# A change to a kernel

A Trainium2 kernel in raw Bass. Each change is traced through the code before it is run; then its result is given, and at the end why.

## The inputs

From the reference program:

~~~python
kernel_name = 'mk_decoder_postln_d2_seqx_r8_69ee01'
~~~

The reference program's inputs, by name, type and shape:

~~~text
x: float32 [32, 128, 128]
ctx_1024: float32 [32, 128, 128]
L0_attn_ln1_g: float32 [128]
L0_attn_ln1_b: float32 [128]
L0_attn_Wqkv: float32 [128, 384]
L0_attn_bqkv: float32 [384]
L0_attn_Wo: float32 [128, 128]
L0_attn_bo: float32 [128]
L0_attn_ln2_g: float32 [128]
L0_attn_ln2_b: float32 [128]
L0_attn_W1: float32 [128, 512]
L0_attn_b1: float32 [512]
L0_attn_W2: float32 [512, 128]
L0_attn_b2: float32 [128]
L0_xattn_W_Q: float32 [16, 128, 8]
L0_xattn_W_K: float32 [16, 128, 8]
L0_xattn_W_V: float32 [16, 128, 8]
L0_xattn_g_w: float32 [128, 128]
L0_xattn_g_b: float32 [128]
L0_xattn_out_w: float32 [128, 128]
L0_xattn_out_b: float32 [128]
L0_ffn_norm1_w: float32 [128]
L0_ffn_norm2_w: float32 [128]
L0_ffn_wq: float32 [128, 128]
L0_ffn_wk: float32 [128, 128]
L0_ffn_wv: float32 [128, 128]
L0_ffn_wo: float32 [128, 128]
L0_ffn_router_w: float32 [128, 8]
L0_ffn_sh_gate: float32 [128, 256]
L0_ffn_sh_up: float32 [128, 256]
L0_ffn_sh_down: float32 [256, 128]
L0_ffn_e_gate: float32 [8, 128, 256]
L0_ffn_e_up: float32 [8, 128, 256]
L0_ffn_e_down: float32 [8, 256, 128]
L1_attn_inW_f: float32 [512, 128]
L1_attn_convW_f: float32 [256, 1, 4]
L1_attn_convB_f: float32 [256]
L1_attn_xpW_f: float32 [40, 256]
L1_attn_dtW_f: float32 [256, 8]
L1_attn_dtB_f: float32 [256]
L1_attn_Alog_f: float32 [256, 16]
L1_attn_Dp_f: float32 [256]
L1_attn_outW_f: float32 [128, 256]
L1_attn_inW_b: float32 [512, 128]
L1_attn_convW_b: float32 [256, 1, 4]
L1_attn_convB_b: float32 [256]
L1_attn_xpW_b: float32 [40, 256]
L1_attn_dtW_b: float32 [256, 8]
L1_attn_dtB_b: float32 [256]
L1_attn_Alog_b: float32 [256, 16]
L1_attn_Dp_b: float32 [256]
L1_attn_outW_b: float32 [128, 256]
L1_xattn_W_Q: float32 [128, 128]
L1_xattn_W_K: float32 [128, 128]
L1_xattn_W_V: float32 [128, 128]
L1_xattn_W_O: float32 [128, 128]
L1_ffn_w_gate: float32 [384, 128]
L1_ffn_w_up: float32 [384, 128]
L1_ffn_w_down: float32 [128, 384]
~~~

## The kernel

This version passes the check below. Parts that the changes do not touch are left out, as marked.

~~~python
from contextlib import ExitStack
import numpy as np
import concourse.bass as bass
from concourse import mybir
ALU = mybir.AluOpType
ACT = mybir.ActivationFunctionType
F32 = mybir.dt.float32
BF16 = mybir.dt.bfloat16
U32 = mybir.dt.uint32
AX_X = mybir.AxisListType.X
B, T, D = 32, 128, 128
G = 4
NG = B // G
GT = G * T
BANK = 512
H, HD = 16, D // 16
# ... lines 17 to 30 left out
    def sb(self, name, shape, dt=F32):
        return self.stack.enter_context(self.nc.sbuf_tensor(f"{self.stage}_{name}", shape, dt))
    def ps(self, name, shape, dt=F32):
        return self.stack.enter_context(self.nc.psum_tensor(f"{self.stage}_{name}", shape, dt))
    def sem(self, name):
        semaphore = self.nc.alloc_semaphore(f"{self.stage}_{name}")
        COUNTED.append(semaphore)
        return semaphore
class Ahead:
# ... lines 40 to 43 left out
    def bring(self, dst, src):
        self.loads.append((dst, src))
    def issue(self, sp):
        for dst, src in self.loads:
# ... lines 48 to 52 left out
class Steps:
    def __init__(self, engine, sem, base=0, per_loop=0):
        self.engine, self.sem, self.base, self.n, self.per_loop = engine, sem, base, 0, per_loop
# ... lines 56 to 58 left out
    def settle(self):
        self.engine.wait_ge(self.sem, self.base + self.n)
# ... lines 61 to 80 left out
def all_rows(vector, n=128):
    return bass.AP(vector.tensor, vector.offset, [[0, n]] + list(vector.ap))
# ... lines 83 to 86 left out
def repeat(ap, n):
    return bass.AP(ap.tensor, ap.offset, [ap.ap[0], [0, n]] + list(ap.ap[1:]))
class Norm:
# ... lines 90 to 127 left out
    def apply_on_scalar(self, nc, act, x, out, n, done):
        act.wait_ge(self.rstd_ready, n + 1)
        nc.scalar.activation(self.minus_mean[:], self.moments[:, :, 0], ACT.Copy, scale=-1.0).then_inc(self.shift_step, 1)
        act.wait_ge(self.shift_step, n * (G + 1) + 1)
        for b in range(G):
            nc.scalar.activation(x[:, b, :], x[:, b, :], ACT.Identity, bias=self.minus_mean[:, b:b + 1]).then_inc(self.shift_step, 1)
        act.wait_ge(self.shift_step, (n + 1) * (G + 1))
        for b in range(G):
            nc.scalar.activation(out(b), x[:, b, :], ACT.Copy, scale=self.rstd[:, b:b + 1]).then_inc(done, 1)
class Parts:
# ... lines 138 to 156 left out
    def put_first(self, nc, slot, qk):
        whole = qk.rearrange("p (n h d) -> p n h d", n=2, d=HD)
        some = lambda n: bn(whole[:, n, 0, 0:1], (HD, H), (0, 3), (1, HD))
        nc.scalar.copy(self.slots(slot, 0, 0, 3, 3), some(0)).then_inc(self.first_ready, 1)
        nc.scalar.copy(self.slots(slot, 1, 0, 1, 3), some(1)).then_inc(self.first_ready, 1)
# ... lines 162 to 171 left out
    def put_second(self, nc, slot):
        nc.scalar.copy(self.slots(slot, 0, 1, 3, 2), self.twice(0)).then_inc(self.second_ready, 1)
        nc.scalar.copy(self.slots(slot, 1, 3, 1, 2), self.twice(1)).then_inc(self.second_ready, 1)
# ... lines 175 to 187 left out
def all_steps(engine, before, step, after=2):
# ... lines 189 to 195 left out
def attention(nc, stage, x_all, y_all, c, p, rope):
    PAIRS, HALF, NS, SLOTS, RING, TOPS = H // 2, 64, 3, 6, 3, 4
    with ExitStack() as stack:
# ... lines 199 to 204 left out
        before = Norm(m, "before", rms=not rope)
# ... lines 206 to 239 left out
        prepared = m.sem("prepared")
        ones_ready = m.sem("ones_ready")
        xn_ready = m.sem("xn_ready")
        filled = [m.sem(f"filled{bank}") for bank in range(2)]
        taken = [m.sem(f"taken{bank}") for bank in range(2)]
# ... lines 245 to 269 left out
        PREPARED = 3
# ... lines 271 to 357 left out
        def _(pe):
            def fill(key, emit):
                bank, n = AT[key]
                if n > 0:
                    pe.wait_ge(taken[bank], n)
                emit(ps_r[:, bank, :]).then_inc(filled[bank], 1)
# ... lines 364 to 370 left out
            def project(name, n, which):
                if which == 0:
                    bank, at = AT[("x", n)]
                    pe.wait_ge(taken[bank], at + 1)
                    if n == 0:
                        pe.wait_ge(loaded, ALL_LOADED)
                fill((name, n), lambda dst: nc.tensor.matmul(dst, w_qk[:, which, :], xnT[:, n % RING, :], start=True, stop=True))
# ... lines 378 to 422 left out
            def values(b):
                slot = b // G % 2
                if b % G == 0:
                    bank, at = AT[("v", b // G)]
                    pe.wait_ge(taken[bank], at + 1)
# ... lines 428 to 444 left out
            def turn_top(b):
                pe.wait_ge(split_ready, b + 1)
                if b == 0:
                    pe.wait_ge(prepared, PREPARED)
# ... lines 449 to 456 left out
            def output(n):
                bank, at = AT[("a", n)]
                pe.wait_ge(taken[bank], at + 1)
# ... lines 460 to 492 left out
        def _(act):
            act.wait_ge(loaded, ALL_LOADED)
            def take(key, emit):
                bank, n = AT[key]
                act.wait_ge(filled[bank], n + 1)
                emit(ps_r[:, bank, :]).then_inc(taken[bank], 1)
            def copy_x(n):
                if n >= RING:
                    bank, at = AT[("v", n - RING)]
                    act.wait_ge(filled[bank], at + 1)
# ... lines 503 to 510 left out
            def split_first(n, which):
                if rope:
                    act.wait_ge(compact_ready[which], n + 1)
                else:
                    bank, at = AT[("qk"[which], n)]
                    act.wait_ge(taken[bank], at + 1)
                if n > 0:
                    act.wait_ge(written[which], 16 * 2 * n)
                nc.scalar.copy(split[:, which, 0, :], compact[:, which, :]).then_inc(first_ready[which], 1)
            def split_second(n, which):
                act.wait_ge(rest_ready[which], n + 1)
                nc.scalar.copy(split[:, which, 1, :], rest[:, which, :]).then_inc(second_ready[which], 1)
            def exponentiate(b, x):
                if x == 0 and b >= 2:
                    act.wait_ge(pv_ready, b - 1)
                for n, r in enumerate((1, 0)):
                    act.wait_ge(e_filled, 4 * b + 2 * x + n + 1)
                    nc.scalar.activation(e[:, b % 2, 2 * x + r, :, :].rearrange("p j t -> p (j t)"), ps_e[:, r, :, :].rearrange("p j t -> p (j t)"),
                                         ACT.Exp, scale=HD ** -0.5).then_inc(e_ready, 1)
            def copy_u(b):
# ... lines 531 to 533 left out
                nc.scalar.copy(attU[:, b % 2, :, :], ps_o[:].rearrange("p (k t) -> p k t", k=NK)).then_inc(attU_ready, 1)
# ... lines 535 to 538 left out
            def write_top(b):
                bank, at = AT[("t", b)]
                act.wait_ge(taken[bank], at + 1)
# ... lines 542 to 570 left out
        def _(pool):
            pool.memset(v_wide[:, :, :, :, HD + 1:QUAD], 0.0).then_inc(prepared, 1)
            pool.memset(v_wide[:, :, :, :, HD], 1.0).then_inc(prepared, 1)
            before.root(nc, pool, c, 0)
            pool.wait_ge(loaded, ALL_LOADED)
            def add_halves(n, which):
                for name in ("qk"[which], "qk"[which] + "r"):
                    bank, at = AT[(name, n)]
                    pool.wait_ge(taken[bank], at + 1)
# ... lines 580 to 586 left out
            def split_top(b):
                pool.wait_ge(top_ready, 4 * b + 4)
                if b >= 2:
                    bank, at = AT[("t", b - 2)]
                    pool.wait_ge(filled[bank], at + 1)
# ... lines 592 to 599 left out
            for s in range(FIRST, LAST + 1):
# ... lines 601 to 612 left out
                if rope and r == 3 and whole(n - LAG_O):
                    g = n - LAG_O
                    bank, at = AT[("o", g)]
                    pool.wait_ge(taken[bank], at + 1)
                    y = y_all[:, g * G:(g + 1) * G, :]
                    nc.gpsimd.tensor_tensor(y, y, repeat(b_o[:], G), ALU.add).then_inc(y_done, 1)
# ... lines 619 to 621 left out
        def _(dve):
            steps = Steps(dve, dve_steps)
            nc.vector.tensor_scalar(minus[:], c.ident[:], -1.0, None, ALU.mult).then_inc(prepared, 1)
            def norm(n, part):
# ... lines 626 to 630 left out
                else:
                    if n > 0:
                        bank, at = AT[("x", n - 1)]
                        dve.wait_ge(filled[bank], at + 1)
# ... lines 635 to 641 left out
            def turn_half(name, n, which, part):
# ... lines 643 to 645 left out
                dve.wait_ge(filled[bank], at + 1)
                lanes = lambda t: t.rearrange("p (g t) -> p g t", g=G)
                dst, table = ((straight, cosT), (turned, sinT))[part]
                nc.vector.scalar_tensor_tensor(out=lanes(dst[:, which, :]), in0=lanes(ps_r[:, bank, :]), scalar=b_qk[:, 2 * which + part:2 * which + part + 1],
                                               in1=repeat(table[:], G), op0=ALU.add, op1=ALU.mult).then_inc(taken[bank], 1)
            def copy_v(n):
# ... lines 652 to 654 left out
                dve.wait_ge(filled[bank], at + 1)
# ... lines 656 to 661 left out
                last.then_inc(taken[bank], 1)
            def divide(b):
                dve.wait_ge(turned_back, b + 1)
                if b >= 2 * G and b % G == 0:
                    bank, at = AT[("a", b // G - 2)]
                    dve.wait_ge(filled[bank], at + 1)
# ... lines 668 to 672 left out
            def add_x(n):
                bank, at = AT[("o", n)]
                dve.wait_ge(filled[bank], at + 1)
                rows = slice(n * G, (n + 1) * G)
                nc.vector.tensor_tensor(y_all[:, rows, :], ps_r[:, bank, :].rearrange("p (g d) -> p g d", g=G), x_all[:, rows, :], ALU.add).then_inc(taken[bank], 1)
# ... lines 678 to 707 left out
            dve.wait_ge(taken[bank], at + 1)
U = 2
def gelu_ffn(nc, stage, x_all, y_all, c, p):
    F = 4 * D
    KF = F // 128
    with ExitStack() as stack:
# ... lines 714 to 717 left out
        before = [Norm(m, f"before{u}") for u in range(U)]
        after = [Norm(m, f"after{u}") for u in range(U)]
# ... lines 720 to 774 left out
        def _(act):
            w.wait(act)
            def copy_turned(i):
                for u in range(U):
                    act.wait_ge(yn_turned, i * U + u + 1)
                    nc.scalar.activation(ynT[:, u, :], ps_a[:, u, :], ACT.Identity, bias=gain[:, 1:2], scale=gain[:, 0:1]).then_inc(ynT_ready, 1)
            def step(i, more):
                for u in range(U):
                    for k in range(KF):
                        act.wait_ge(h_ready, (i * U + u) * KF + k + 1)
                        nc.scalar.activation(hidden[:, u, k, :], ps_h[:, k, :], ACT.Gelu, bias=b1[:, k:k + 1]).then_inc(gelu_ready, 1)
# ... lines 786 to 790 left out
        def _(pool):
# ... lines 792 to 794 left out
            def step(i, more):
# ... lines 796 to 798 left out
                for u in range(U):
# ... lines 800 to 802 left out
                    nc.gpsimd.tensor_tensor(skip[:, u, :, :], skip[:, u, :, :], repeat(b2[:], G), ALU.add).then_inc(skip_ready, 1)
# ... lines 804 to 839 left out
def retention(nc, stage, x_all, ctx_dram, c, p):
    with ExitStack() as stack:
# ... lines 842 to 852 left out
        gate = m.sb("gate", [T, G, D])
# ... lines 854 to 861 left out
        after = Norm(m, "after")
        ps_s = m.ps("ps_s", [T, NJ, NK, T])
        ps_t = m.ps("ps_t", [T, 2, BANK])
# ... lines 865 to 973 left out
        def _(act):
            def step(i, b):
                if exists(i, b + 1):
                    for at, dst in enumerate((parts.qT, parts.kT)):
                        act.wait_ge(turn_filled, (i * G + b + 1) * 2 + at + 1)
                        nc.scalar.copy(dst[:, (b + 1) % 2, :, :], ps_t[:, at, :].bitcast(BF16)).then_inc(turn_taken, 1)
                    act.wait_ge(proj_taken, i * G + b + 2)
                    nc.scalar.activation(gate[:, (b + 1) % G, :], gate_in[:, (b + 1) % 2, :], ACT.Silu).then_inc(gate_ready, 1)
# ... lines 982 to 988 left out
                if exists(i, b - 1):
                    act.wait_ge(pv_ready, i * G + b)
                    nc.scalar.copy(retT[:], ps_o[:, 0, :]).then_inc(retT_ready, 1)
                if exists(i, b - 2) or exists(i, b + 3):
# ... lines 993 to 995 left out
                    nc.scalar.copy(inT[:, a0:a1, :], ps_a[:, a0 * T:a1 * T]).then_inc(turned_copied, 1)
# ... lines 997 to 1116 left out
def moe(nc, stage, x_all, y_all, c, p):
    E, F = 8, 256
    KF = F // 128
    ORDER = [E] + list(range(E))
    with ExitStack() as stack:
# ... lines 1122 to 1128 left out
        before = Norm(m, "before", rms=True)
        after = Norm(m, "after")
# ... lines 1131 to 1143 left out
        at = m.sb("at", [T, G, 2])
# ... lines 1145 to 1149 left out
        W, BLOCK = 3 * 3 * D, 32
# ... lines 1151 to 1262 left out
        def _(act):
            act.wait_ge(loaded, ALL_LOADED)
            def copy_turned(n):
                act.wait_ge(yn_turned, n + 1)
                nc.scalar.activation(ynT[:, n % 2, :], ps_a[:], ACT.Copy, scale=gain[:, 0:1]).then_inc(ynT_ready, 1)
# ... lines 1268 to 1467 left out
LOG1P_PAIRS = ((-2.3216868965700623, 0.43240693515853734), (-1.4247360163770746, 2.7021040781646755), (-0.08225193472242764, 3.257469309635712), (1.009357716033338, 1.1060625663063521))
class Fills:
    def __init__(self, base, bank=0):
        self.base, self.bank, self.n = base, bank, 0
    def next(self):
        self.n += 1
# ... lines 1474 to 1481 stand in the diff
    SLOTS = 4
    H_SLOTS = 8
    AHEAD = 2
    DIAG_AHEAD = 2
    HT = T // 2
    with ExitStack() as stack:
# ... lines 1488 to 1496 stand in the diff
        bc = m.sb("bc", [R + 2 * N, 2, 2, G // 2, T])
        c_rows = nc.dram_tensor(f"{stage}_c_rows", (2, N, 2, G // 2 * T), F32).ap()
        pre = m.sb("pre", [128, DT, GT])
        soft = m.sb("soft", [128, DT, GT])
        poly = m.sb("poly", [128, DT, GT])
        square = c.y_all[:].rearrange("p (k t g) d -> p k t (g d)", k=len(LOG1P_PAIRS), t=DT)
        centre = m.sb("centre", [128, len(LOG1P_PAIRS)])
# ... lines 1504 to 1516 left out
        after = Norm(m, "after")
        ps_b = m.ps("ps_b", [128, 2, 2, C2, G // 2, T])
        ps_y = m.ps("ps_y", [128, 2, GT])
        ps_t = m.ps("ps_t", [128, 2, BANK])
        prepared = m.sem("prepared")
# ... lines 1522 to 1527 stand in the diff
        act_steps = m.sem("act_steps")
        square_ready = m.sem("square_ready")
        silu_ready = m.sem("silu_ready")
# ... lines 1531 to 1540 left out
        g_ready = m.sem("g_ready")
        x_ready = m.sem("x_ready")
        dve_steps = m.sem("dve_steps")
# ... lines 1544 to 1552 stand in the diff
        def fillings(d, s, more):
            head = d == 0 or more
            n = (s == AT_OUT and d == 0)
            return n + head * (2 * (s == AT_BC) + (s in AT_DELTA) + (s in AT_DUT)) + more * ((s == AT_X and d == 0) + (s in AT_CONV) + (s in AT_Z))
        def fillings_before(d, s, more=True):
# ... lines 1558 to 1563 stand in the diff
            def write_rows(d, copied):
                sp.wait_ge(taken, copied)
                sp.dma_start(c_rows[d].rearrange("n o t -> n (o t)"), bc[R + N:R + 2 * N, d, :, :, :].rearrange("n o g t -> n (o g t)")).then_inc(c_written, 16)
            def spread_rows(d, chunk, written=None):
                for o in range(2):
                    if o == 1 and written is not None:
                        sp.wait_ge(c_written, written)
                    sp.dma_start(c_all[:, chunk % SLOTS, o, :, :, :].rearrange("p n g t -> p n (g t)"),
                                 all_rows(c_rows[d, chunk * C2:(chunk + 1) * C2, o, :])).then_inc(c_ready[chunk % SLOTS], 16)
            def group(i, more, first=False):
# ... lines 1574 to 1595 left out
        def _(pe):
            w.wait(pe)
            def fill(f, emit):
                seq, bank = f.next()
                pe.wait_ge(taken, seq + 1)
                emit(ps_t[:, bank, :]).then_inc(filled, 1)
                return seq
            def turn_x(f, n):
                def emit(dst):
                    for b in range(G):
# ... lines 1606 to 1623 stand in the diff
                        last = nc.tensor.matmul(dst[0:R + 2 * N, :], w_bc[:, d, t, :], u[:, d, t, :], start=(t == 0), stop=(t == DT - 1))
                    return last
                fill(f, emit)
            def half_of(src, d, t, at, odd):
                first = (at // 2 * 2 + odd) * T + at % 2 * HT
                return src[:, d, t, first:first + HT]
            def b_columns(f, d):
                def emit(dst):
                    for at in range(G):
                        for t in range(DT):
                            for odd in range(2):
                                last = nc.tensor.matmul(dst[odd * HT:(odd + 1) * HT, at * N:(at + 1) * N], half_of(u, d, t, at, odd), w_bc[:, d, t, R:R + N],
# ... lines 1636 to 1676 left out
            def output(f, n, part):
                bank = (f.bank + f.n) % 2
                if part == 0:
                    pe.wait_ge(g_ready, n * 2 + 2)
                    pe.wait_ge(taken, f.base + f.n + 1)
# ... lines 1682 to 1686 left out
                if part == 1:
                    f.next()
                    nc.tensor.matmul(ps_t[:, bank, :], twice[:], x_all[:, n * G:(n + 1) * G, :], start=False, stop=True, skip_group_check=True).then_inc(filled, 1)
            def copied(f):
                pe.wait_ge(taken, f.base + f.n + ALL_TAKEN)
            def group(i, more, first=False):
                f = Fills(i * PER + PRO, PRO)
                for d in range(2):
                    head = d == 0 or more
                    nd = 1 - d
# ... lines 1697 to 1703 stand in the diff
                            turn_x(f, i + 1)
                        if head:
                            if s == AT_BC:
# ... lines 1707 to 1709 left out
                            for t in range(DT):
                                if s == AT_DELTA[t]:
                                    if t == 0:
                                        copied(f)
                                    delta_in(f, nd, t)
                                if s == AT_DUT[t]:
                                    pe.wait_ge(du_ready, i * 2 + d + 2)
# ... lines 1717 to 1730 stand in the diff
                            output(f, i - 1, s - AT_OUT + 1)
                        if s % DT == 1 and not (first and d == 0 and s < LAG):
                            if s == LAG:
                                if not (first and d == 0):
# ... lines 1735 to 1737 left out
                            sum_states(q - LAG, (s - LAG) % S)
                    if not head:
                        sum_states(i * (2 * S) + d * S + S - DT, S - DT)
                return f
            f = Fills(0)
# ... lines 1743 to 1764 stand in the diff
            copied(f)
            b_rows(0, 0, 0, 0, spare=True)
            assert f.n == PRO
            group(0, True, first=True)
# ... lines 1769 to 1774 left out
        def _(act):
            w.wait(act)
            act.sem_inc(taken, ALL_TAKEN)
            act.wait_ge(prepared, PREPARED)
            def take(f, emit):
                seq, bank = f.next()
                act.wait_ge(filled, seq + 1)
                emit(ps_t[:, bank, :]).then_inc(taken, 1)
            def halve(f):
                take(f, lambda src: nc.scalar.activation(total[:], src.rearrange("p (g d) -> p g d", g=G), ACT.Copy, scale=0.5))
            def finish(n):
                after.apply_on_scalar(nc, act, total, lambda b: x_all[:, n * G + b, :], n, x_ready)
# ... lines 1787 to 1798 stand in the diff
                act.wait_ge(taken, f.base + f.n + ALL_TAKEN)
                nc.scalar.activation(uz[:, d, :, :], xz[:], ACT.Silu).then_inc(silu_ready, 1)
            def copy_bc(f, d):
                take(f, lambda src: nc.scalar.copy(bc[:, d, :, :, :], src[0:R + 2 * N, :].rearrange("n (g o t) -> n o g t", g=G // 2, o=2)))
            def copy_b(f, d):
                take(f, lambda src: nc.scalar.copy(b_col[:, d, :, :], src[:, 0:G * N].rearrange("p (g n) -> p g n", g=G)))
            def copy_du(f, d, t):
                take(f, lambda src: nc.scalar.copy(duT[:, d, t, :, :], src.rearrange("p (g d) -> p g d", g=G)))
            def softplus(f, steps, d, t, n):
# ... lines 1808 to 1810 left out
                if t == DT - 1:
                    act.wait_ge(taken, f.base + f.n + ALL_TAKEN)
# ... lines 1813 to 1817 left out
                    for k in range(len(LOG1P_PAIRS)):
                        nc.scalar.activation(square[:, k, :, :], soft[:], ACT.Square, bias=centre[:, k:k + 1]).then_inc(square_ready, 1)
# ... lines 1820 to 1827 left out
            def group(i, more, first=False):
                f = Fills(i * PER + PRO, PRO)
                steps = Steps(act, act_steps, i * 4 + 2, 4)
                for d in range(2):
                    head = d == 0 or more
                    nd = 1 - d
                    for s in range(S):
# ... lines 1835 to 1840 left out
                        if s == AT_X and d == 0 and more:
                            copy_x(f)
                        if head:
                            if s == AT_SILU:
                                if not (first and d == 0):
                                    act.wait_ge(g_ready, i * 2 + d)
                                silu(f, nd)
                            if s == AT_BC:
                                copy_bc(f, nd)
                                copy_b(f, nd)
                            for t in range(DT):
# ... lines 1852 to 1857 stand in the diff
                                if s == AT_CONV[t]:
                                    copy_u(f, d, t)
                                if s == AT_Z[t]:
# ... lines 1861 to 1863 left out
                        if s == AT_FINISH and d == 0 and not first:
                            finish(i - 1)
                return f
            f = Fills(0)
# ... lines 1868 to 1873 stand in the diff
            copy_bc(f, 0)
            copy_b(f, 0)
            nc.scalar.activation(a_neg[:], a_log[:], ACT.Exp).then_inc(pre_exp, 1)
            steps = Steps(act, act_steps)
            for t in range(DT):
# ... lines 1879 to 1884 stand in the diff
                copy_du(f, 0, t)
            act.wait_ge(delta_ready, 1)
            act.wait_ge(a_ready, 1)
            for q in range(AHEAD):
                exps(q, 0, q, spare=True)
            group(0, True, first=True)
            for i in range(1, NG - 1):
                group(i, True)
            f = group(NG - 1, False)
            halve(f)
            finish(NG - 1)
# ... lines 1896 to 1902 stand in the diff
            flat = lambda t: t.rearrange("p o n g t -> p (o n g t)")
            def spread_b(d, set_chunk):
                chunk = set_chunk % CH
# ... lines 1906 to 1911 left out
            def group(i, more, first=False):
                for d in range(2):
                    head = d == 0 or more
                    for s in range(S):
# ... lines 1916 to 1918 left out
                        if s % DT == 0:
                            ahead = s // DT + DIAG_AHEAD
                            if ahead == CH and head:
                                pool.wait_ge(taken, taken_by(i, fillings_before(d, AT_BC + 1, more)))
# ... lines 1923 to 1931 left out
            pool.wait_ge(prepared, PREPARED)
            pool.wait_ge(taken, 1 + 2 * DT + 2 + ALL_TAKEN)
# ... lines 1934 to 1936 left out
            group(0, True, first=True)
            for i in range(1, NG - 1):
                group(i, True)
            group(NG - 1, False)
            after.root(nc, pool, c, NG - 1)
# ... lines 1942 to 1949 stand in the diff
            dve.sem_inc(prepared, 1)
            for d in range(2):
                for t in range(DT):
# ... lines 1953 to 1960 stand in the diff
                    steps.then(nc.vector.scalar_tensor_tensor(out=poly[:], in0=square[:, k, :, :], scalar=LOG1P_PAIRS[k][1], in1=poly[:] if k else soft[:],
                                                              op0=ALU.add, op1=ALU.mult))
                    steps.settle()
# ... lines 1964 to 1971 left out
            def total_of(steps, n, copied):
                dve.wait_ge(taken, copied)
                after.take_moments(nc, steps, total[:])
            def group(i, more, steps, first=False):
                for d in range(2):
                    head = d == 0 or more
                    nd = 1 - d
                    for s in range(S):
                        q = i * (2 * S) + d * S + s
                        dve.wait_ge(b_ready, q + 1)
                        dve.wait_ge(decay_ready, q + 1)
                        if not (first and d == 0 and s < H_SLOTS):
                            dve.wait_ge(y_done, i * S + (d * S + s - H_SLOTS) // DT + 1)
                        row = lambda t: t.rearrange("p o n g t -> p (o n g t)")
                        nc.vector.tensor_tensor_scan(row(h[:, s % H_SLOTS, :, :, :, :]), row(decay[:, s % SLOTS, :, :, :, :]), row(ps_b[:, s % 2, :, :, :, :]), 0.0, ALU.mult, ALU.add).then_inc(h_ready, 1)
                        if s == AT_GATE and not (first and d == 0):
                            gating(nd, i * 2 + d - 1)
                        if head:
                            if s in AT_LOG:
# ... lines 1991 to 2005 stand in the diff
            assert steps.n == FIRST
            for i in range(1, NG - 1):
                steps = Steps(dve, dve_steps, i * per_loop + HEAD + FIRST - per_loop, per_loop)
# ... lines 2009 to 2013 left out
            total_of(steps, NG - 1, taken_by(NG - 1, fillings_before(1, S, False) + 1))
def cross_attention(nc, stage, x_all, ctx_dram, c, p):
# ... lines 2016 to 2021 left out
    with ExitStack() as stack:
# ... lines 2023 to 2029 left out
        xT = m.sb("xT", [D, GT])
# ... lines 2031 to 2040 left out
        after = Norm(m, "after")
        ps_s = m.ps("ps_s", [T, NJ, XK, N2])
        ps_t = m.ps("ps_t", [T, 2, BANK])
# ... lines 2044 to 2048 left out
        filled = m.sem("filled")
        taken = m.sem("taken")
# ... lines 2051 to 2069 left out
        ALL_TAKEN = 2
# ... lines 2071 to 2074 left out
        def _(sp):
# ... lines 2076 to 2078 left out
            for i in range(1, NG):
                sp.wait_ge(filled, (i - 1) * PER + 2)
                sp.dma_start(ctx[:], ctx_dram[:, i * G:(i + 1) * G, :]).then_inc(group_in, 16)
        @block.tensor
        def _(pe):
            def fill(seq, emit):
                pe.wait_ge(taken, seq + 1)
                emit(ps_t[:, seq % 2, :]).then_inc(filled, 1)
# ... lines 2087 to 2096 left out
            def project(i):
                pe.wait_ge(taken, i * PER + 2 + ALL_TAKEN)
                for o, (w, src) in enumerate(((w_q, xT), (w_q, xT), (w_k, ctxT), (w_k, ctxT))):
                    k = o % 2
                    fill(i * PER + 2 + o, lambda dst: nc.tensor.matmul(dst, w[:, k * XD:k * XD + T], src[:], start=True, stop=True))
            def values_in(i):
                if i >= 3:
                    pe.wait_ge(total_ready, i - 2)
                pe.wait_ge(taken, i * PER + 2 + ALL_TAKEN)
# ... lines 2106 to 2109 left out
            def scores(n):
                i, pair = n // PAIRS, n % PAIRS
                if pair == 0:
                    pe.wait_ge(taken, (i + 1) * PER + ALL_TAKEN)
# ... lines 2114 to 2178 left out
        def _(act):
            act.sem_inc(taken, ALL_TAKEN)
            def copy_out(seq, dst):
                act.wait_ge(filled, seq + 1)
                nc.scalar.copy(dst, ps_t[:, seq % 2, :]).then_inc(taken, 1)
            def exp(n):
                act.wait_ge(shifted, n + 1)
                nc.scalar.activation(e[:, n % E_SLOTS, :, :], e[:, n % E_SLOTS, :, :], ACT.Exp, scale=XD ** -0.5).then_inc(exp_ready, 1)
            def copy_attention(n):
                act.wait_ge(values_ready, n + 1)
                nc.scalar.copy(attT[:, n % PAIRS, :], ps_o[:, 0, :]).then_inc(att_ready, 1)
# ... lines 2190 to 2211 left out
        def _(pool):
# ... lines 2213 to 2221 left out
            def weigh(n):
                pool.wait_ge(inv_ready, n + 1)
                nc.gpsimd.tensor_tensor(e[:, n % E_SLOTS, :, :], e[:, n % E_SLOTS, :, :], repeat(inv[:, n % 2, :], XH), ALU.mult).then_inc(att_w_ready, 1)
# ... lines 2225 to 2233 left out
        def _(dve):
            steps = Steps(dve, dve_steps)
            def shift(n):
# ... lines 2237 to 2242 left out
                nc.vector.tensor_tensor(e[:, n % E_SLOTS, :, :], s, repeat(top[:, n % 2, :], XH), ALU.subtract).then_inc(shifted, 1)
# ... lines 2244 to 2267 left out
def quant_ffn(nc, stage, x_all, out_dram, c, p):
    F = 3 * 128
    KF = F // 128
# ... lines 2271 to 2273 left out
    with ExitStack() as stack:
# ... lines 2275 to 2280 left out
        scale = m.sb("scale", [128, 5])
# ... lines 2282 to 2289 left out
        gate = m.sb("gate", [128, NG, KF, GT])
# ... lines 2291 to 2295 left out
        after = [Norm(m, f"after{u}") for u in range(2)]
# ... lines 2297 to 2379 left out
        def _(act):
            act.wait_ge(w_turned, 1)
            nc.scalar.copy(w_T[:], ps_f[:, 0, :, 0:F]).then_inc(wT_ready, 1)
            def copy_x(n):
                act.wait_ge(xq_turned, n + 1)
                nc.scalar.copy(xqT[:, n % 2, :], ps_x[:, n % 2, :]).then_inc(xqT_ready, 1)
            def copy_ff(n):
                for w, dst in ((W_GATE, gate), (W_UP, up)):
                    for k in range(KF):
                        act.wait_ge(ff_ready, n * 2 * KF + w * KF + k + 1)
                        nc.scalar.copy(dst[:, n, k, :], ps_f[:, w, k, :]).then_inc(ff_taken, 1)
            def sigmoid(n):
# ... lines 2392 to 2397 left out
                nc.scalar.activation(s, s, ACT.Identity, bias=magic[:, 0:1], scale=65536.0).then_inc(sig_steps, 1)
                act.wait_ge(sig_steps, 2 * n + 2)
                nc.scalar.activation(s, s, ACT.Identity, bias=magic[:, 1:2]).then_inc(sig_ready, 1)
            def round_up(n):
                nc.scalar.activation(up_of(n), up_of(n), ACT.Identity, bias=magic[:, 0:1], scale=column_of(inv, A_UP)).then_inc(up_shifted, 1)
                act.wait_ge(up_shifted, n + 1)
                nc.scalar.activation(up_of(n), up_of(n), ACT.Identity, bias=magic[:, 1:2]).then_inc(up_ready, 1)
            def round_swish(n):
                nc.scalar.activation(gate_of(n), gate_of(n), ACT.Identity, bias=magic[:, 0:1], scale=inv_swish[:]).then_inc(swish_shifted, 1)
                act.wait_ge(swish_shifted, n + 1)
                nc.scalar.activation(gate_of(n), gate_of(n), ACT.Identity, bias=magic[:, 1:2]).then_inc(swish_rounded, 1)
            def round_hidden(n):
                if n >= 2:
                    act.wait_ge(down_ready, n - 1)
                nc.scalar.activation(hidden_of(n), gate_of(n), ACT.Identity, bias=magic[:, 0:1], scale=column_of(inv, A_OUT)).then_inc(hidden_shifted, 1)
                act.wait_ge(hidden_shifted, n + 1)
                nc.scalar.activation(hidden_of(n), hidden_of(n), ACT.Identity, bias=magic[:, 1:2]).then_inc(hidden_ready, 1)
# ... lines 2415 to 2441 left out
        def _(dve):
# ... lines 2443 to 2448 left out
            def round_x(n):
# ... lines 2450 to 2454 left out
                nc.vector.tensor_scalar(xq[:, n % 2, :, :], xq[:, n % 2, :, :], MAGIC, column_of(scale, A_X), ALU.subtract, ALU.mult).then_inc(xq_ready, 1)
# ... lines 2456 to 2460 left out
            def round_gate(n):
                steps.then(nc.vector.tensor_scalar(gate_of(n), gate_of(n), column_of(inv, A_GATE), MAGIC, ALU.mult, ALU.add))
                steps.settle()
                nc.vector.tensor_scalar(gate_of(n), gate_of(n), MAGIC, column_of(scale, A_GATE), ALU.subtract, ALU.mult).then_inc(gate_ready, 1)
# ... lines 2465 to 2571 left out
def gelu_weights(nc, stack, a):
    p, w, F = "L0_attn_", Ahead(nc, stack, "gelu"), 4 * D
    KF = F // 128
# ... lines 2575 to 2583 left out
def retention_weights(nc, stack, a):
# ... lines 2585 to 2589 left out
    for dst, name in ((w.w_qg[:, 0:D], "W_Q"), (w.w_qg[:, D:2 * D], "g_w"), (w.w_kv[:, 0:D], "W_K"), (w.w_kv[:, D:2 * D], "W_V"), (w.w_o[:], "out_w")):
        w.bring(dst, a[p + name])
    w.bring(w.b_g[:], all_rows(a[p + "g_b"]))
    w.bring(w.b_o[:], all_rows(a[p + "out_b"]))
    for dst, name in ((w.cos, "xpos_cos"), (w.sin, "xpos_sin"), (w.decay, "decay")):
        w.bring(dst[:], a[name])
    w.bring(w.ctx[:], a["ctx_1024"].rearrange("b t d -> t b d")[:, 0:G, :])
# ... lines 2597 to 2603 stand in the diff
    w.w_out = w.m.sb("w_out", [128, 2, DT, D])
# ... lines 2605 to 2611 stand in the diff
        w.bring(w.a_log[:, d, :, :], q("Alog").rearrange("(t q) n -> q t n", q=128))
        w.bring(w.d_skip[:, d, :], q("Dp").rearrange("(t q) -> q t", q=128))
        w.bring(w.w_bc[:, d, :, :], q("xpW").rearrange("(t q) n -> q t n", q=128))
        for r in range(2):
            at = (DT + r) * 128
            w.bring(w.w_in[:, d, at:at + 128].rearrange("p (t j) -> p t j", t=DT),
                    q("inW")[:, DT * 128:].rearrange("p (t r j) -> p t r j", t=DT, r=2)[:, :, r, :])
        for t in range(DT):
            w.bring(w.w_out[t * HT:(t + 1) * HT, d, :, :], q("outW").rearrange("(t r j) n -> t j r n", t=DT, r=2)[t])
# ... lines 2621 to 2655 left out
def tables():
# ... lines 2657 to 2665 left out
    base = (np.arange(0, HD, 2, dtype=f) + f(0.4 * HD)) / f(1.4 * HD)
    power = (np.arange(-(T // 2), T - T // 2, dtype=f) / f(512.0))[:, None]
    scale = (base[None, :] ** power).astype(f)
# ... lines 2669 to 2717 left out
~~~

## The check

Each version is built for the chip and then run in the instruction-level simulator with its race detector on. The run must end, and the outputs must be finite and agree with the reference within bounds. A version can fail by a data race, a semaphore race, a deadlock, NaN or inf, wrong values, a read of memory that it has not written, or a refusal by the build. The simulator fills memory that was never written with NaN and refuses most reads of bytes that still belong to an earlier tile.

## Change 1, to the kernel above

~~~diff
--- before.py
+++ after.py
@@ -1474,8 +1474,6 @@
         return self.base + self.n - 1, (self.bank + self.n - 1) % 2
 def mamba(nc, stage, x_all, c, p):
     DT, N, R, W = 2, 16, D // 16, 4
-    PAD = W - 1
-    TP = T + PAD
     C2 = 2
     CH = N // C2
     S = CH * DT
@@ -1488,9 +1486,9 @@
         m = Mem(nc, stack, stage)
         w = p["weights"]
         w.used_here()
-        w_in, w_tap, b_conv, w_bc, w_dt, b_dt, a_log, d_skip, w_out = w.w_in, w.w_tap, w.b_conv, w.w_bc, w.w_dt, w.b_dt, w.a_log, w.d_skip, w.w_out
+        w_in, w_conv, b_conv, w_bc, w_dt, b_dt, a_log, d_skip, w_out = w.w_in, w.w_conv, w.b_conv, w.w_bc, w.w_dt, w.b_dt, w.a_log, w.d_skip, w.w_out
         a_neg = m.sb("a_neg", [128, 2, DT, N])
-        xT = m.sb("xT", [D, 2, G, TP])
+        xT = m.sb("xT", [D, 2, G, T])
         uz = m.sb("uz", [128, 2, 2 * DT, GT])
         u, sz = uz[:, :, 0:DT, :], uz[:, :, DT:2 * DT, :]
         xz = m.sb("xz", [128, 2 * DT, GT])
@@ -1522,6 +1520,8 @@
         a_ready = m.sem("a_ready")
         filled = m.sem("filled")
         taken = m.sem("taken")
+        u_begun = m.sem("u_begun")
+        tap_done = m.sem("tap_done")
         c_written = m.sem("c_written")
         c_ready = [m.sem(f"c_ready{slot}") for slot in range(SLOTS)]
         pre_exp = m.sem("pre_exp")
@@ -1544,9 +1544,9 @@
         block = stack.enter_context(nc.Block())
         PRO = 15
         PER = 2 * 10 + 2
-        PREPARED = 6 + len(LOG1P_PAIRS) + 2 * DT
+        PREPARED = 3 + len(LOG1P_PAIRS) + 2 * DT
         ALL_TAKEN = 2
-        AT_X, AT_SILU, AT_BC, AT_DELTA, AT_LOG, AT_CONV, AT_Z = 1, 3, 5, (6, 7), (8, 9, 10, 11, 12), (10, 12), (8, 13)
+        AT_X, AT_SILU, AT_BC, AT_DELTA, AT_LOG, AT_CONV, AT_Z = 1, 3, 5, (6, 7), (8, 9, 10, 11, 12), (13, 14), (8, 10)
         AT_DUT = (14, 15)
         AT_GATE, AT_OUT, AT_TOTAL, AT_ROOT, AT_FINISH = 2, 4, 6, 7, 11
         LAG = 3
@@ -1558,6 +1558,8 @@
             return sum(fillings(0, r, more) for r in range(S if d else s)) + sum(fillings(1, r, more) for r in range(s if d else 0))
         def taken_by(i, n):
             return i * PER + (PRO + ALL_TAKEN + n)
+        def conv_bank(d, t):
+            return (PRO + fillings_before(d, AT_CONV[t]) + (AT_CONV[t] in AT_DUT)) % 2
         assert PER == fillings_before(1, S)
         @block.sync
         def _(sp):
@@ -1606,18 +1608,8 @@
                         last = nc.tensor.transpose(dst[:, b * T:(b + 1) * T], x_all[:, n * G + b, :], c.ident[:])
                     return last
                 fill(f, emit)
-            def conv(f, d, t, part):
-                bank = (f.bank + f.n) % 2
-                if part == 0:
-                    pe.wait_ge(taken, f.base + f.n + 1)
-                for k in range(part * W // 2, (part + 1) * W // 2):
-                    last = nc.tensor.matmul(ps_t[:, bank, :], w_tap[:, d, k, t * 128:(t + 1) * 128], xT[:, d, :, k:k + T], start=(k == 0), stop=(k == W - 1))
-                if part == 1:
-                    f.next()
-                    last.then_inc(filled, 1)
-            def gate(f, d, t):
-                at = (DT + t) * 128
-                fill(f, lambda dst: nc.tensor.matmul(dst, w_in[:, d, at:at + 128], xT[:, d, :, PAD:TP], start=True, stop=True))
+            def project(f, d, at):
+                fill(f, lambda dst: nc.tensor.matmul(dst, w_in[:, d, at * 128:(at + 1) * 128], xT[:, d, :, :], start=True, stop=True))
             def bc_dt(f, d):
                 def emit(dst):
                     for t in range(DT):
@@ -1697,7 +1689,9 @@
                     for s in range(S):
                         q = i * (2 * S) + d * S + s
                         if s + 1 < S or head:
-                            if s + 1 == S or (s == 0 and not (first and d == 0)):
+                            if s + 1 == S:
+                                pe.wait_ge(taken, taken_by(i, fillings_before(d, AT_DUT[0], more) + 1))
+                            if s == 0 and not (first and d == 0):
                                 copied(f)
                             b_rows(q + 1, d if s + 1 < S else nd, (s + 1) % S, (s + 1) % 2, spare=first and d == 0 and s == 0)
                         if s == AT_X and d == 0 and more:
@@ -1717,14 +1711,10 @@
                                     turn_du(f, nd, t)
                         if more:
                             for t in range(DT):
-                                if s == AT_CONV[t] - 1:
-                                    if t == 0 and d == 0:
-                                        pe.wait_ge(taken, taken_by(i, fillings_before(0, AT_X + 1)))
-                                    conv(f, d, t, 0)
                                 if s == AT_CONV[t]:
-                                    conv(f, d, t, 1)
+                                    project(f, d, t)
                                 if s == AT_Z[t]:
-                                    gate(f, d, t)
+                                    project(f, d, DT + t)
                         if d == 0 and first and s == AT_OUT:
                             fill(f, lambda dst: nc.tensor.matmul(dst, c.ident[:], repeat(c.ident[:], G), start=True, stop=True))
                         elif d == 0 and not first and s in (AT_OUT - 1, AT_OUT):
@@ -1743,22 +1733,16 @@
             turn_x(f, 0)
             pe.wait_ge(prepared, PREPARED)
             copied(f)
-            for t in range(DT):
-                conv(f, 0, t, 0)
-                conv(f, 0, t, 1)
-            for t in range(DT):
-                gate(f, 0, t)
+            for at in range(2 * DT):
+                project(f, 0, at)
             pe.wait_ge(silu_ready, 1)
             bc_dt(f, 0)
             b_columns(f, 0)
             copied(f)
             for t in range(DT):
                 delta_in(f, 0, t)
-            for t in range(DT):
-                conv(f, 1, t, 0)
-                conv(f, 1, t, 1)
-            for t in range(DT):
-                gate(f, 1, t)
+            for at in range(2 * DT):
+                project(f, 1, at)
             pe.wait_ge(du_ready, 1)
             for t in range(DT):
                 turn_du(f, 0, t)
@@ -1787,12 +1771,16 @@
             def copy_x(f):
                 def emit(src):
                     src = src.rearrange("p (g t) -> p g t", g=G)
-                    nc.scalar.copy(xT[:, 0, :, PAD:TP], src)
+                    nc.scalar.copy(xT[:, 0, :, :], src)
                     back = bn(src[:, 0, T - 1:T], (T, G), (-1, T))
-                    return nc.scalar.copy(xT[:, 1, :, PAD:TP], back)
+                    return nc.scalar.copy(xT[:, 1, :, :], back)
                 take(f, emit)
             def copy_u(f, d, t):
-                take(f, lambda src: nc.scalar.activation(xz[:, t, :], src, ACT.Identity, bias=b_conv[:, d, t:t + 1]))
+                seq, bank = f.next()
+                act.wait_ge(filled, seq + 1)
+                nc.scalar.activation(xz[:, t, :], ps_t[:, bank, :], ACT.Identity, bias=b_conv[:, d, t:t + 1], scale=w_conv[:, d, t, W - 1:W]).then_inc(u_begun, 1)
+            def taps_added(f):
+                act.wait_ge(taken, f.base + f.n + ALL_TAKEN)
             def copy_z(f, d, t):
                 take(f, lambda src: nc.scalar.copy(xz[:, DT + t, :], src))
             def silu(f, d):
@@ -1852,6 +1840,8 @@
                                 if s == AT_DELTA[t]:
                                     softplus(f, steps, nd, t, i * 2 + d + 1)
                                 if s == AT_DUT[t]:
+                                    if more:
+                                        taps_added(f)
                                     copy_du(f, nd, t)
                         if more:
                             for t in range(DT):
@@ -1868,6 +1858,7 @@
             copy_x(f)
             for t in range(DT):
                 copy_u(f, 0, t)
+            taps_added(f)
             for t in range(DT):
                 copy_z(f, 0, t)
             silu(f, 0)
@@ -1879,6 +1870,7 @@
                 softplus(f, steps, 0, t, None)
             for t in range(DT):
                 copy_u(f, 1, t)
+            taps_added(f)
             for t in range(DT):
                 copy_z(f, 1, t)
             for t in range(DT):
@@ -1896,7 +1888,6 @@
             act.wait_ge(x_ready, NG * G)
         @block.gpsimd
         def _(pool):
-            pool.memset(xT[:, :, :, 0:PAD], 0.0).then_inc(prepared, 1)
             for slot in range(SLOTS):
                 last = pool.memset(decay[:, slot, :, :, :, 0], 0.0)
             last.then_inc(prepared, 1)
@@ -1942,8 +1933,6 @@
         @block.vector
         def _(dve):
             w.wait(dve)
-            for d in range(2):
-                nc.vector.tensor_tensor(w_tap[:, d, :, :], w_tap[:, d, :, :], repeat(w_in[:, d, 0:DT * 128], W), ALU.mult).then_inc(prepared, 1)
             nc.vector.tensor_tensor(halves[:], c.ident[:, 0:HT], c.ident[:, HT:T], ALU.add).then_inc(halves_made, 1)
             nc.vector.tensor_scalar(twice[:], c.ident[:], 2.0, None, ALU.mult).then_inc(prepared, 1)
             dve.wait_ge(halves_made, 1)
@@ -1953,8 +1942,15 @@
                     nc.vector.tensor_scalar(skip_diag[:, d, t, :], halves[:], d_skip[:, d, t:t + 1], None, ALU.mult).then_inc(prepared, 1)
             for k in range(len(LOG1P_PAIRS)):
                 nc.vector.memset(centre[:, k:k + 1], LOG1P_PAIRS[k][0]).then_inc(prepared, 1)
-            dve.wait_ge(pre_exp, 1)
-            nc.vector.tensor_scalar(a_neg[:], a_neg[:], -1.0, None, ALU.mult).then_inc(a_ready, 1)
+            def taps(d, t, n, bank):
+                dve.wait_ge(u_begun, n + 1)
+                z = ps_t[:, bank, :].rearrange("p (g t) -> p g t", g=G)
+                sum_so_far = xz[:, t, :].rearrange("p (g t) -> p g t", g=G)
+                for k in range(1, W):
+                    if k > 1:
+                        dve.wait_ge(tap_done, n * (W - 2) + k - 1)
+                    nc.vector.scalar_tensor_tensor(out=sum_so_far[:, :, k:T], in0=z[:, :, 0:T - k], scalar=w_conv[:, d, t, W - 1 - k:W - k], in1=sum_so_far[:, :, k:T],
+                                                   op0=ALU.mult, op1=ALU.add).then_inc(tap_done if k < W - 1 else taken, 1)
             def log1p(steps, n, part):
                 for k in ((0,), (1,), (2,), (3,), ())[part]:
                     dve.wait_ge(square_ready, n * len(LOG1P_PAIRS) + k + 1)
@@ -1991,15 +1987,24 @@
                                 log1p(steps, i * 2 + d + 1, s - AT_LOG[0])
                             if s == AT_LOG[-1]:
                                 deltas(nd)
+                        if more and s in AT_CONV:
+                            t = AT_CONV.index(s)
+                            taps(d, t, 2 * DT + i * 2 * DT + d * DT + t, conv_bank(d, t))
                         if d == 0 and not first:
                             if s == AT_TOTAL:
                                 total_of(steps, i - 1, taken_by(i, fillings_before(0, AT_OUT + 1, more)))
             HEAD = len(LOG1P_PAIRS)
             FIRST, per_loop = 2 * HEAD, 2 * HEAD + 2 * G
             steps = Steps(dve, dve_steps)
+            for t in range(DT):
+                taps(0, t, t, (1 + t) % 2)
+            dve.wait_ge(pre_exp, 1)
+            nc.vector.tensor_scalar(a_neg[:], a_neg[:], -1.0, None, ALU.mult).then_inc(a_ready, 1)
             for part in range(len(AT_LOG)):
                 log1p(steps, 0, part)
             deltas(0)
+            for t in range(DT):
+                taps(1, t, DT + t, (9 + t) % 2)
             assert steps.n == HEAD
             steps = Steps(dve, dve_steps, HEAD)
             group(0, True, steps, first=True)
@@ -2597,7 +2602,7 @@
     return w
 def mamba_weights(nc, stack, a):
     w, DT, N, R, W, HT = Ahead(nc, stack, "mam"), 2, 16, D // 16, 4, T // 2
-    w.w_in, w.w_tap = w.m.sb("w_in", [D, 2, 2 * DT * 128]), w.m.sb("w_tap", [D, 2, W, DT * 128])
+    w.w_in, w.w_conv = w.m.sb("w_in", [D, 2, 2 * DT * 128]), w.m.sb("w_conv", [128, 2, DT, W])
     w.b_conv, w.w_bc = w.m.sb("b_conv", [128, 2, DT]), w.m.sb("w_bc", [128, 2, DT, R + 2 * N])
     w.w_dt, w.b_dt = w.m.sb("w_dt", [R, 2, DT * 128]), w.m.sb("b_dt", [128, 2, DT])
     w.a_log, w.d_skip = w.m.sb("a_log", [128, 2, DT, N]), w.m.sb("d_skip", [128, 2, DT])
@@ -2605,7 +2610,8 @@
     for d, s in enumerate(("f", "b")):
         q = lambda name: a[f"L1_attn_{name}_{s}"]
         w.bring(w.w_in[:, d, 0:DT * 128], q("inW")[:, 0:DT * 128])
-        w.bring(w.w_tap[:, d, :, :], all_rows(q("convW")))
+        for k in range(W):
+            w.bring(w.w_conv[:, d, :, k], q("convW")[k].rearrange("(t q) -> q t", q=128))
         w.bring(w.b_conv[:, d, :], q("convB").rearrange("(t q) -> q t", q=128))
         w.bring(w.w_dt[:, d, :], q("dtW"))
         w.bring(w.b_dt[:, d, :], q("dtB").rearrange("(t q) -> q t", q=128))
~~~

### Trace

1. The hunks in order.
 - Constants: `PAD` and `TP` go.
 - Setup: `w_tap` becomes `w_conv`, and `xT` becomes `[D, 2, G, T]`.
 - Semaphores: `u_begun` and `tap_done` are new.
 - Schedule: `PREPARED` goes 6→3 plus terms, `AT_CONV` (10,12)→(13,14), `AT_Z` (8,13)→(8,10).
 - `conv_bank` is new.
 - PE: `conv` and `gate` become `project`, and the wait before `b_rows` at `s + 1 == S` changes.
 - PE group and prologue: one matmul per filling, and the explicit wait for `AT_X` goes.
 - ACT: `copy_x` has no pad; `copy_u` scales by the last tap and increments `u_begun`; `taps_added` is new.
 - Pool: the `xT` memset goes.
 - DVE: the `w_tap` product goes, `taps` is added in prologue and groups, and the `a_neg` lines move.
 - Weights: four small loads per direction replace one broadcast.

2. `prepared`. The old 6 was the xT memset (1), decay memset (1), `w_tap` (2), `twice` (1) and `dve.sem_inc` (1). Three increments go, so 3 remain, plus 4 `centre` and 4 `skip_diag`. The total of 11 equals `3 + len(LOG1P_PAIRS) + 2 * DT`.

3. Weights. `convW` was brought whole into `[W, DT*128]`, so `convW[k]` is a row of 256, split "(t q) -> q t" as for `convB`. The destination `w_conv[:, d, :, k]` is [128, 2] with element step 4. Partitions come from dim 0, and k = 0..3, d = 0..1 cover all 16 columns. Both readers follow `w.wait(act)` and `w.wait(dve)`. `w_tap` held 8192 bytes per partition and `w_conv` holds 64, so space shrinks.

4. Values. The old tap k read `xT[k:k+T]` of a tensor padded by 3, which is x delayed by 3−k with weight convW[k]·inW. Now z = inW·x, ACT writes `scale*z + bias` with weight W−1 (delay 0), and DVE adds `z[:, :, 0:T - k]` times `w_conv[W-1-k]` to `[:, :, k:T]` for k = 1, 2, 3. These are the same delays and weights, and the bias enters once. The view has a separate g dim, so no tap crosses from one batch row to the next. Direction 1 reads the reversed copy, as before. `xT` has no unwritten bytes: `copy_x` writes both whole halves.

5. Operands. `scalar_tensor_tensor` has one PSUM tensor (z), one SBUF tensor and an SBUF pointer scalar, all starting at partition 0. The Trainium skill allows a VectorE instruction at most one PSUM tensor input, and this has one. Output and `in1` are the same bytes in the same pattern. `ACT.Identity` with pointer bias and scale is legal. The `project` output is 512 fp32, one bank.

6. Does each tap see its predecessor? k=1 and k=2 increment `tap_done`; k=2 waits n·2+1 and k=3 waits n·2+2. For n=0 that is 1 and 2; for n=4 it is 9 and 10, after 8 from n = 0..3. k=3 increments `taken` alone. n runs 0,1 and 2,3 in the prologue, then 4 + 4i + 2d + t, the order of `copy_u` on ACT, so `u_begun >= n+1` names the right copy. The last n is 4+24+3 = 31.

7. Banks. Prologue fillings: x 0; conv 1,2; z 3,4; bc 5; b 6; delta 7,8; conv 9,10; z 11,12; du 13,14. That makes 15 = `PRO`. `(1 + t) % 2` and `(9 + t) % 2` match. Group, d=0: X, OUT, BC 2, delta 2, Z 2 make 8 before s=13, so conv 0 is filling 23, bank 1. At s=14 du comes first on PE, then conv 1 is filling 25, bank 1; `conv_bank` gives (15+9+1)%2 = 1. For d=1 they are 33 and 35, bank 1. The group total is 12+10 = 22 = `PER`, even, so i does not alter parity.

8. Now `taken` has two incrementing engines: can an ACT increment overtake a DVE one and release a bank early? Group order is z1 (ACT), conv0 (DVE), du0 (ACT), conv1 (DVE), du1 (ACT). Before `copy_du`, `taps_added(f)` waits base+f.n+2, every filling counted so far: conv0 at s=14, conv1 at s=15. Next, d=1 or the next group, starts after du1.
 In the other direction DVE waits `u_begun`, raised by an ACT instruction issued after z1 or du0. The Trainium skill calls ScalarE's queue strict FIFO. The existing `copy_x` shows the same dependence: only its second copy increments `taken`, while PE reads both halves. So the increments form one sequence. The prologue has `taps_added` after each pair of `copy_u`, and two adjacent conv fillings are both DVE's, in order. Closed.

9. PSUM conflict. PE's conv 1 fill at filling 25 waits `taken >= 26`, meaning fillings 0..23 released, so conv0's last tap has read bank 1. While DVE reads bank 1, du0 may be written in bank 0. ACT's `copy_u` ends before DVE starts, by `u_begun`. Separate banks otherwise.

10. xz. `silu` waits for every filling, whose last conv count is DVE's k=3 increment, so it reads the summed values. The next `copy_u` on xz follows that `silu` on ACT, with copies and waits between. In the prologue `silu(f, 0)` precedes `copy_u(f, 1, t)` similarly, and DVE touches xz only after that copy's `u_begun`.

11. Removed wait for x. The first read of the new xT in group i is now z0 at s=8, filling base+6 (X, OUT, BC 2, delta 2 precede). Its `fill` waits until base+4 is released, X being base+0. Closed. Overwriting xT at s=1 follows the prior d=1 projections, whose `filled` ACT met in `copy_u` and `copy_z`.

12. `b_rows` wait. At s=15 `taken_by(i, fillings_before(d, 14, more) + 1)` counts through du0. The next direction's step 0 uses t = 0. Step 1 (t = 1) is emitted at s=0 behind `copied(f)`, which includes du1. In the last group, `more=False` drops conv, z and X from the count, matching the skipped fillings; d=1 does not reach this line at s=15, head being false. The body of `b_rows` is left out; its t per step is inferred from `s % DT`, used elsewhere.

13. Deadlock. Prologue DVE: taps(0), then `pre_exp`, then log1p, deltas(0), taps(1). ACT issues copy_u(0) before the `a_neg` Exp, and the softplus squares before copy_u(1). Its `taps_added` for d=1 waits for taps that follow deltas(0), which need only earlier ACT work on the printed lines. PE's fillings 11 and 12 wait for these taps, and `du_ready` comes from deltas. No cycle.
 Group: DVE at s=13 scans, then waits ACT's copy at s=13, which needs PE's projection at s=13. PE emits `b_rows(14)` first, needing of DVE only earlier scans. At s=14 ACT waits DVE's s=13 taps, PE waits du from `deltas` at s=12, and DVE's second taps wait ACT's s=14. Dependence always runs to an earlier step or to an engine earlier in the same step.

14. Other users. `steps.n` is untouched by `taps`, so both asserts hold. Pool's `1 + 2*DT + 2 + ALL_TAKEN` = 9 still means fillings 0..6. The group formulas use `fillings_before`, which reads the new `AT_*` sets.

15. Forecast: no fault found. The riskiest new access is DVE releasing ps_t through `taken`, shared with ACT; `taps_added` before each following ACT take, with `u_begun` the other way, closes it. Residual risk lies in left-out bodies and in how the detector views the two incrementing engines.

Verdict before the run: it passes the check (chance of passing: 86 in 100).

### Result

The version passed the check.

## Why change 1 passed

A near version deadlocked:

~~~text
DeadlockException: Deadlock detected!
simulate(): machine quiescent with 25 timeline(s) still parked — deadlock:
  core 0 I-18528: parked on SemWait { wait: SyncWait { sync_type: semaphore, id: 108, ant_name: Some("mam_taken"), wait_mode: sem_ge_imm, wait_value: Some(8), wait_reg: None }, receive_overhead_ns: 0 }
  core 0 I-18970: parked on SemWait { wait: SyncWait { sync_type: semaphore, id: 108, ant_name: Some("mam_taken"), wait_mode: sem_ge_imm, wait_value: Some(4), wait_reg: None }, receive_overhead_ns: 29 }
[cut]
~~~

From that version to this one:

~~~diff
--- before.py
+++ after.py
@@ -1943,6 +1943,4 @@
             for k in range(len(LOG1P_PAIRS)):
                 nc.vector.memset(centre[:, k:k + 1], LOG1P_PAIRS[k][0]).then_inc(prepared, 1)
-            dve.wait_ge(pre_exp, 1)
-            nc.vector.tensor_scalar(a_neg[:], a_neg[:], -1.0, None, ALU.mult).then_inc(a_ready, 1)
             def taps(d, t, n, bank):
                 dve.wait_ge(u_begun, n + 1)
@@ -2001,4 +1999,6 @@
             for t in range(DT):
                 taps(0, t, t, (1 + t) % 2)
+            dve.wait_ge(pre_exp, 1)
+            nc.vector.tensor_scalar(a_neg[:], a_neg[:], -1.0, None, ALU.mult).then_inc(a_ready, 1)
             for part in range(len(AT_LOG)):
                 log1p(steps, 0, part)
~~~

The easiest break is the prologue order between the Vector and Scalar engines. `taps_added(f)` now stands after the first two `copy_u` calls, so ACT waits until `taken` reaches 3 + 2 = 5, which needs DVE's last tap on both convolution fillings. Only later does ACT issue `nc.scalar.activation(a_neg[:], a_log[:], ACT.Exp).then_inc(pre_exp, 1)`.

The line that keeps this right is `taps(0, t, t, (1 + t) % 2)` ahead of `dve.wait_ge(pre_exp, 1)`. DVE releases fillings 1 and 2 first, then waits for the Exp.

The near version kept the `pre_exp` wait above the definition of `taps`. DVE then waited for the Exp, and ACT waited for taps queued behind that wait: a cycle. `taken` stops at 2 + 1 = 3 (`act.sem_inc(taken, ALL_TAKEN)` plus the release of x). The wait for 4 is likely PE's `pe.wait_ge(taken, seq + 1)` for the first z filling, seq 3. The wait for 8 is likely `sp.wait_ge(taken, copied)` for the bc copy (filling 5). The message names neither engine, and the cut part may hold the ACT and DVE waits.

The deciding rule comes from the code: each engine takes its own waits in program order. Behaviour on a chip was not run.

The trace in hindsight. Step 13 decided it: it lists "taps(0), then `pre_exp`, then log1p" and finds no cycle, though it does not spell out that ACT's `taps_added` before the Exp makes that order necessary. The pass settles, for the simulator, the doubt in step 15 about two engines incrementing `taken`. Steps 12 and 13 rested on left-out bodies: the t used by `b_rows`, and its needing "only earlier scans". Step 8 rested on ScalarE's strict FIFO queue for the order of ACT's increments; the simulator pass does not settle that for the chip.

To carry over. When an engine's work is split so that a second engine finishes it and the first waits for that, check every wait the second engine executes before its share, and confirm that its increment does not stand behind the first engine's new wait.
